# A change to a kernel

A Trainium2 kernel in raw Bass. Each change is traced through the code before it is run; then its result is given, and at the end why.

## The inputs

The reference program's inputs, by name, type and shape:

~~~text
x: float32 [2, 1024, 256]
ctx_1024: float32 [2, 64, 256]
mask_Bx1x1xS2_ff0: float32 [2, 1, 1, 64]
L0_attn_fwd_norm: float32 [256]
L0_attn_fwd_inproj: float32 [1024, 256]
L0_attn_fwd_convw: float32 [512, 4]
L0_attn_fwd_convb: float32 [512]
L0_attn_fwd_xproj: float32 [96, 512]
L0_attn_fwd_dtw: float32 [512, 64]
L0_attn_fwd_dtb: float32 [512]
L0_attn_fwd_Alog: float32 [512, 16]
L0_attn_fwd_Dp: float32 [512]
L0_attn_fwd_outproj: float32 [256, 512]
L0_attn_bwd_norm: float32 [256]
L0_attn_bwd_inproj: float32 [1024, 256]
L0_attn_bwd_convw: float32 [512, 4]
L0_attn_bwd_convb: float32 [512]
L0_attn_bwd_xproj: float32 [96, 512]
L0_attn_bwd_dtw: float32 [512, 64]
L0_attn_bwd_dtb: float32 [512]
L0_attn_bwd_Alog: float32 [512, 16]
L0_attn_bwd_Dp: float32 [512]
L0_attn_bwd_outproj: float32 [256, 512]
L0_attn_normf: float32 [256]
L0_xattn_Wq: float32 [256, 256]
L0_xattn_Wk: float32 [256, 256]
L0_xattn_Wv: float32 [256, 256]
L0_xattn_Wo: float32 [256, 256]
L0_ffn_ln1_g: float32 [256]
L0_ffn_ln1_b: float32 [256]
L0_ffn_ln2_g: float32 [256]
L0_ffn_ln2_b: float32 [256]
L0_ffn_w_qkv: float32 [256, 768]
L0_ffn_w_o: float32 [256, 256]
L0_ffn_w_gate: float32 [256, 8]
L0_ffn_w1: float32 [8, 256, 1024]
L0_ffn_b1: float32 [8, 1024]
L0_ffn_w2: float32 [8, 1024, 256]
L0_ffn_b2: float32 [8, 256]
L1_attn_norm_w: float32 [256]
L1_attn_in_proj_w: float32 [1024, 256]
L1_attn_conv_w: float32 [512, 1, 4]
L1_attn_conv_b: float32 [512]
L1_attn_x_proj_w: float32 [48, 512]
L1_attn_dt_proj_w: float32 [512, 16]
L1_attn_dt_proj_b: float32 [512]
L1_attn_A_log: float32 [512, 16]
L1_attn_D: float32 [512]
L1_attn_out_proj_w: float32 [256, 512]
L1_xattn_Wq: float32 [256, 256]
L1_xattn_bq: float32 [256]
L1_xattn_Wk: float32 [256, 256]
L1_xattn_bk: float32 [256]
L1_xattn_Wv: float32 [256, 256]
L1_xattn_bv: float32 [256]
L1_xattn_Wo: float32 [256, 256]
L1_xattn_bo: float32 [256]
L1_ffn_cn_w1: float32 [256, 256]
L1_ffn_cn_b1: float32 [256]
L1_ffn_cn_w2: float32 [256, 128]
L1_ffn_cn_b2: float32 [128]
L1_ffn_cn_w3: float32 [128, 64]
L1_ffn_cn_b3: float32 [64]
L1_ffn_cn_w4: float32 [64, 1]
L1_ffn_cn_b4: float32 [1]
L1_ffn_gc_w1: float32 [256, 128]
L1_ffn_gc_b1: float32 [128]
L1_ffn_gc_w2: float32 [128, 64]
L1_ffn_gc_b2: float32 [64]
L1_ffn_gc_w3: float32 [64, 1]
L1_ffn_gc_b3: float32 [1]
L1_ffn_adaptive_range: float32 [1]
~~~

## The kernel

This version passes the check below. Parts that the changes do not touch are left out, as marked.

~~~python
from contextlib import ExitStack
import concourse.bass as bass
from concourse import mybir
F32 = mybir.dt.float32
BF16 = mybir.dt.bfloat16
ACT = mybir.ActivationFunctionType
ALU = mybir.AluOpType
AX = mybir.AxisListType
P = 128
B, S, D = 2, 1024, 256
T = B * S
KD = D // P
CH = 512
NCH = T // CH
BCH = S // CH
EI = 512
EB = EI // P
NS = 16
# ... lines 19 to 21 left out
EPS = 1e-5
class Core:
    def __init__(self, nc, ctx, dram):
        self.nc, self.ctx, self.dram = nc, ctx, dram
# ... lines 26 to 29 left out
class Scope:
    def __init__(self, core):
        self.core, self.stack = core, ExitStack()
# ... lines 33 to 38 left out
    def __exit__(self, *what):
        self.stack.__exit__(*what)
        core = self.core
        if self.ends:
            for sem in core.cleared:
                core.nc.release_semaphore(sem)
            core.cleared = []
        for sem in self.sems:
            core.nc.gpsimd.sem_clear(sem)
        core.cleared += self.sems
    def sb(self, name, shape, dt=F32):
        return self.stack.enter_context(self.core.nc.sbuf_tensor(self.tag + name, shape, dt))
    def psum(self, name, shape, dt=F32):
        return self.stack.enter_context(self.core.nc.psum_tensor(self.tag + name, shape, dt))
    def sem(self, name):
        self.sems.append(self.core.nc.alloc_semaphore(self.tag + name))
        return self.sems[-1]
    def gather_sem(self, name):
        return self.core.nc.alloc_semaphore(self.tag + name)
# ... lines 58 to 62 left out
def start(core, consts):
    nc = core.nc
    with core.scope() as s:
        ident, ones = consts["ident"], consts["ones"]
        loaded, cleared, made = s.sem("loaded"), s.sem("cleared"), s.sem("made")
# ... lines 68 to 87 left out
def norm(core, consts, src, dst, center, weight=None, bias=None, add_to=None, prefetch=()):
# ... lines 89 to 178 left out
def own(units):
    return units - lent(units)
def mixers(core, consts, xn, res, x, runs, post, source=None):
    dram = core.dram
    CHUNKS = [(r, b, c) for r in range(len(runs)) for b in range(B) for c in range(BCH)]
# ... lines 184 to 186 left out
    with core.scope() as s:
# ... lines 188 to 201 left out
        gate = s.sb("gate", [P, EB, CH])
# ... lines 203 to 214 left out
        rows_d = core.nc.dram_tensor(f"{first}_rows", (2, 2 * NS, CH), F32, kind="Internal").ap()
# ... lines 216 to 233 left out
        product_ready, product_used, y_read, y_ready = (s.sem("product_ready"), s.sem("product_used"),
# ... lines 235 to 240 left out
        def place(kind, g, count):
            for m in range(count):
                tile[kind, g, m] = len(tile)
        for kind, count in (("x", EB), ("conv", EB), ("rows", 1), ("dt", EB)):
# ... lines 245 to 273 left out
        def _(sp):
# ... lines 275 to 277 left out
            def store_rows(g):
                w = tile["rows", g, 0]
                sp.wait_ge(work_free[w % 2], w // 2 + 1)
                sp.dma_start(rows_d[g % 2], xd[BC0:XD, :]).then_inc(stored, 16)
                sp.wait_ge(stored, 16 * (g + 1))
# ... lines 283 to 312 left out
                    reload(tile["gate", g, EB - 1], w_in[:, :, EI:2 * EI], dram[f"{name}_in"][:, :, EI:2 * EI], in_z_loaded)
# ... lines 314 to 321 left out
        def _(pe):
# ... lines 323 to 347 left out
            def conv(g, m, j):
                w, source = tile["conv", g, m], tile["x", g, m]
# ... lines 350 to 357 left out
                w = tile["gate", g, m]
# ... lines 359 to 378 left out
            def steps_of(g, m):
                w, source = tile["dt", g, m], tile["rows", g, 0]
# ... lines 381 to 557 left out
        def _(act):
# ... lines 559 to 600 left out
                w = tile["gate", g, m]
# ... lines 602 to 606 left out
                for w in (tile["gate", g, EB - 2], tile["gate", g, EB - 1]):
                    act.wait_ge(work_free[w % 2], w // 2 + 1)
                act.activation(gate[:], gate[:], ACT.Silu).then_inc(gate_ready, 1)
            def store_rows(g):
                w = tile["rows", g, 0]
                if g:
                    act.wait_ge(stored, 16 * g)
                act.wait_ge(work_ready[w % 2], w // 2 + 1)
                act.activation(xd[:], bank(w)[0:XD], ACT.Copy).then_inc(work_free[w % 2], 1)
# ... lines 616 to 640 left out
            def decay(g, i):
# ... lines 642 to 648 left out
                act.activation(psum[:, unit % SCANS, :], dt[:, g % 2, i // NS, :], ACT.Exp,
                               scale=a_neg[CHUNKS[g][0]][:, i:i + 1]).then_inc(decay_ready, 1)
# ... lines 651 to 814 left out
HD = D // H
SK = 64
QT = S // P
HB = P // HD
PAIRS = H // 2
def cross_attention(core, consts, name, x, causal):
    dram = core.dram
    with core.scope() as s:
# ... lines 823 to 843 left out
        banks = s.psum("banks", [P, 8, CH])
# ... lines 845 to 870 left out
        mixed, summed, den_log, den_ready, o_ready = (s.sem("mixed"), s.sem("summed"), s.sem("den_log"),
# ... lines 872 to 900 left out
        def _(pe):
# ... lines 902 to 1001 left out
            def shift(c, k):
# ... lines 1003 to 1023 left out
            def mix(c, k):
# ... lines 1025 to 1045 left out
                mm.then_inc(summed, 1)
# ... lines 1047 to 1082 left out
        def _(dve):
# ... lines 1084 to 1088 left out
            def scale(c):
# ... lines 1090 to 1093 left out
            def maxima(c, i):
# ... lines 1095 to 1099 left out
                dve.tensor_reduce(nmax[:, i % 2, :].rearrange("p (r h) -> p r h", r=HH),
                                  banks[:, SC:SC + HH, cs].rearrange("p r (h s) -> p r h s", s=SK),
                                  AX.X, ALU.max, negate=True).then_inc(maxed, 1)
# ... lines 1103 to 1109 left out
            def add(c, m):
                dve.wait_ge(out_ready, KD * c + m + 1)
                xs = x[:, m, at(c)]
# ... lines 1113 to 1115 left out
            dve.tensor_copy(ones_pair[:], consts["pair_mask"][:].unsqueeze(2).to_broadcast([P, 2, HD])).then_inc(made, 1)
# ... lines 1117 to 1145 left out
            for b in range(B):
                for j in range(2):
                    last = dve.tensor_scalar(
# ... lines 1149 to 1151 left out
                last.then_inc(vd_ready, 1)
# ... lines 1153 to 1171 left out
        def _(act):
# ... lines 1173 to 1182 left out
            def exp_var(c):
                act.wait_ge(log_ready, c + 1)
                act.activation(rstd[:, c % 2, :], rstd[:, c % 2, :], ACT.Exp, scale=-0.5).then_inc(rstd_ready, 1)
# ... lines 1186 to 1190 left out
            def store_nmax(c):
# ... lines 1192 to 1194 left out
                act.activation(nmax_t[:], banks[:, GB + 2, :], ACT.Copy).then_inc(nmax_ready, 1)
            def exp_scores(c, k):
                b = c // BCH
                for half in range(2):
                    act.wait_ge(shifted, 4 * c + 2 * k + half + 1)
                    if c:
                        act.wait_ge(summed, KD * (c - 1) + k + 1)
                    scores = banks[:, SC + 2 * half:SC + 2 * half + 2, :]
                    to = probs[:, k, 2 * half:2 * half + 2, :]
                    if causal:
                        act.activation(to, scores, ACT.Exp, scale=HD ** -0.5).then_inc(probs_ready, 1)
# ... lines 1206 to 1208 left out
            def invert(c, k):
                act.wait_ge(summed, KD * c + k + 1)
# ... lines 1211 to 1214 left out
                act.activation(rden[:, k, :], rden[:, k, :], ACT.Exp, scale=-1.0).then_inc(den_ready, 1)
# ... lines 1216 to 1249 left out
        def _(pool):
# ... lines 1251 to 1267 left out
            def scale(c):
# ... lines 1269 to 1273 left out
            for c in range(NCH):
# ... lines 1275 to 1282 left out
                if c + 2 < NCH:
                    scale(c + 2)
HH = 4
PARTS = 3
QPARTS, KPARTS = (0, 0, 0, 1, 1, 2), (0, 1, 2, 0, 1, 0)
STACK = len(QPARTS) * HD
VW = 32
SLOTS = 3
WEIGHT_BANKS = (2, 3, 7)
# ... lines 1292 to 1298 stand in the diff
        w_v = s.sb("w_v", [P, KD, D])
        w_o = s.sb("w_o", [P, KD, D])
        late = s.sb("late", [P, 2, P])
# ... lines 1302 to 1314 left out
        on = s.sb("on", [P, B * QT, H, HD])
        square = probs[:, 0:HH, :].rearrange("p (c k) t -> p c k t", k=KD)
        rstd = probs[:, HH:2 * HH, :].rearrange("p (c r) t -> p c r t", r=2)
        banks = s.psum("banks", [P, 8, CH])
# ... lines 1319 to 1335 left out
        scored, exp_done, pv_done, ot_copied = s.sem("scored"), s.sem("exp_done"), s.sem("pv_done"), s.sem("ot_copied")
# ... lines 1337 to 1361 left out
        def _(sp):
            sp.dma_start(lns[:], dram["lns"]).then_inc(lns_loaded, 16)
# ... lines 1364 to 1367 left out
            def store_parts(c):
                sp.wait_ge(split3, 4 * (c + 1))
                for which in range(2):
                    for part in range(PARTS):
                        for k in range(KD):
                            sp.dma_start(
                                qk_d[which, part, k * HB:(k + 1) * HB, :, c * CH:(c + 1) * CH]
                                .rearrange("h e t -> (h e) t"),
                                parts[:, c % 2, part, which * KD + k, :]).then_inc(parts_stored[c % 2], 16)
# ... lines 1377 to 1387 left out
            def store_rows(q):
                sp.wait_ge(row_ready, q + 1)
                for part in range(PARTS):
                    sp.dma_start(stack_q[STACK + part:STACK + part + 1, q % SLOTS, :, :],
                                 row[:, q % 2, part, :]).then_inc(row_stored[q % 2], 16)
# ... lines 1393 to 1406 left out
        def _(pe):
# ... lines 1408 to 1469 left out
            def turn_max(q):
# ... lines 1471 to 1475 left out
                pe.transpose(banks[0:HH * QT, 6, 0:P], umax[:, q % 2, :, :].rearrange("p j t -> p (j t)"),
                             consts["ident"][:]).then_inc(turned, 1)
            def weight_tile(q, u, j):
# ... lines 1479 to 1487 left out
                if i >= len(WEIGHT_BANKS):
                    pe.wait_ge(exp_done, i - len(WEIGHT_BANKS) + 1)
# ... lines 1490 to 1498 left out
            def mix_heads(q, u):
# ... lines 1500 to 1503 left out
                pe.wait_ge(exp_done, q * TILES + (u + 1) * HH)
# ... lines 1505 to 1575 left out
        def _(dve):
# ... lines 1577 to 1601 left out
            def maxima(q, k):
# ... lines 1603 to 1608 left out
                dve.tensor_reduce(to, banks[:, i % 2, 0:w], AX.X, ALU.max).then_inc(max_read, 1)
# ... lines 1610 to 1613 left out
            def store_row(q):
# ... lines 1615 to 1617 left out
                low = banks[0:HH * QT, 6, 0:P]
                dve.tensor_scalar(row[:, q % 2, 0, :], low, -1.0, None, ALU.mult).then_inc(row_split, 1)
# ... lines 1620 to 1627 left out
            def norm_heads(q, half):
# ... lines 1629 to 1634 left out
                dve.tensor_tensor(on[:, t0:t0 + QT // 2, g * HH:(g + 1) * HH, :], m[:, :, :, 0:HD],
                                  rden[:, half].to_broadcast([P, QT // 2, HH, HD]), ALU.mult).then_inc(misc_read, 1)
# ... lines 1637 to 1681 left out
        def _(act):
            def square_x(c):
# ... lines 1684 to 1686 left out
                act.activation(square[:, c % 2, :, :], res[:, :, tok(c)], ACT.Square).then_inc(ln_squared, 1)
            def rstd_of(c):
# ... lines 1689 to 1691 left out
                act.activation(rstd[:, c % 2, 0, :], banks[:, VARS[c], :], ACT.Ln, bias=consts["eps"][:, 1:2],
                               scale=1.0 + EPS).then_inc(h_log, 1)
                act.wait_ge(h_log, c + 1)
                act.activation(rstd[:, c % 2, 0, :], rstd[:, c % 2, 0, :], ACT.Exp, scale=-0.5).then_inc(h_rstd, 1)
# ... lines 1696 to 1700 left out
                act.activation(rstd[:, c % 2, 1, :], rstd[:, c % 2, 1, :], ACT.Exp, scale=-0.5).then_inc(res_rstd, 1)
            def split_qk(c, m):
# ... lines 1703 to 1706 left out
                act.activation(parts[:, c % 2, 0, m, :], banks[:, QK_BANKS[c][m], :], ACT.Copy,
                               scale=HD ** -0.5 if m < KD else 1.0).then_inc(split, 1)
            def cast_rest(c, m):
                i = 4 * c + m
                act.wait_ge(rest_ready, i + 1)
                act.activation(parts[:, c % 2, 1, m, :], rest[:, m % 2, :], ACT.Copy).then_inc(cast, 1)
            def store_v(t):
# ... lines 1714 to 1716 left out
                act.activation(v[:, t, :, 0:HD], banks[:, V_BANKS[t % 2], 0:D].rearrange("p (h e) -> p h e", h=H),
                               ACT.Copy).then_inc(v_free, 1)
# ... lines 1719 to 1737 left out
            def exp_tile(q, u, j):
# ... lines 1739 to 1745 left out
                act.activation(probs[:, u % 2 * HH + j, 0:w], banks[:, WEIGHT_BANKS[i % len(WEIGHT_BANKS)], 0:w], ACT.Exp)\
                   .then_inc(exp_done, 1)
            def copy_out(q, half):
# ... lines 1749 to 1751 left out
                act.activation(ot[:, half, :], banks[:, 4 + half, :], ACT.Copy).then_inc(ot_copied, 1)
# ... lines 1753 to 1761 left out
            for t2 in range(B * QT // 2):
                act.wait_ge(ot_ready, 2 * t2 + 2)
                act.activation(o[:, :, t2 * 2 * P:(t2 + 1) * 2 * P].rearrange("p k (t c) -> p t k c", t=2),
                               banks[:, t2 % 4, :].rearrange("p (t k c) -> p t k c", t=2, k=KD),
                               ACT.Copy).then_inc(ot_stored, 1)
        @block.gpsimd
        def _(pool):
# ... lines 1769 to 1773 left out
            def scale_res(c):
                pool.wait_ge(h_ready, KD * (c + 1))
                pool.wait_ge(res_rstd, c + 1)
# ... lines 1777 to 1783 stand in the diff
                for m in range(4):
                    last_part(c, m)
                scale_res(c)
# ... lines 1787 to 1792 left out
                    pool.wait_ge(ones_made, 1)
                scale_res(c)
NSL = 256
# ... lines 1796 to 1820 stand in the diff
        size_cmp = s.sb("size_cmp", [P, E, E])
# ... lines 1822 to 1836 stand in the diff
        up = banks[:, 0:4, :].rearrange("p b (f t) -> p (b f) t", f=2)
        turned = banks[:, 4:6, :].rearrange("p b (f t) -> p (b f) t", f=2)
        xs_t = banks[:, 4:6, :]
        down = banks[:, 6:8, :]
        lg = banks[:, 6, 0:NT * E].rearrange("p (t e) -> p t e", e=E)
# ... lines 1842 to 1903 stand in the diff
                    pe.wait_ge(ht_ready, t // 2 - 1)
                for k in range(KD):
                    mm = pe.transpose(turned[:, t % 4, k * P:(k + 1) * P], h[:, k, t * P:(t + 1) * P],
                                      consts["ident"][:])
# ... lines 1908 to 1911 left out
            pe.matmul(ranks, ahead[:, 0, :], by_expert, start=True, stop=True)
            pe.matmul(totals, ahead[:, 1, :], by_expert, start=True, stop=True)\
              .then_inc(counted, 1)
            pe.wait_ge(gate_ready, 1)
# ... lines 1916 to 1931 stand in the diff
                pe.wait_ge(w1_loaded[b % 2], (b // 2 + 1) * 16)
                for f in range(FB):
                    if b and f % 2 == 0:
                        pe.wait_ge(hidden_ready, (b - 1) * FB + f + 2)
# ... lines 1936 to 1939 left out
                        mm.then_inc(up_ready, 1)
            def second(b):
                pe.wait_ge(w2_loaded[b % 2], (b // 2 + 1) * 16)
# ... lines 1943 to 1948 stand in the diff
                                       hidden[:, b % 2, f, half * P:(half + 1) * P],
                                       w2[:, b % 2, f * D:(f + 1) * D],
                                       start=(f == 0), stop=(f == FB - 1))
# ... lines 1952 to 1955 left out
            for b in range(NB):
# ... lines 1957 to 1967 left out
            pe.wait_ge(xt_ready, NB)
            for t2 in range(2):
                bias(t2)
            for t in range(NT):
                pe.wait_ge(y_ready, t + 1)
# ... lines 1973 to 1978 left out
                if t % 2 and t + 4 < NT:
                    bias(t // 2 + 2)
        @block.vector
        def _(dve):
            done = [0]
            def link(ins):
                done[0] += 1
                ins.then_inc(step, 1)
# ... lines 1987 to 1992 stand in the diff
            dve.wait_ge(exp_done, 1)
# ... lines 1994 to 2008 stand in the diff
            link(dve.reciprocal(top_inv, top))
            dve.tensor_tensor(gate, kept, wide(top_inv), ALU.mult).then_inc(gate_ready, 1)
            dve.wait_ge(counted, 1)
            running = count.rearrange("p t e -> p (t e)")
            link(dve.tensor_tensor_scan(running, again[:], totals, 0.0, ALU.mult, ALU.add))
            by_tile = running.rearrange("p (e t) -> p e t", e=E)
            dve.tensor_tensor(size_cmp[:], by_tile[:, :, NT - 1:NT].to_broadcast([P, E, E]),
                              sizes[:].unsqueeze(1).to_broadcast([P, E, E]), ALU.is_gt)
# ... lines 2017 to 2022 left out
            link(dve.tensor_tensor(blocks[:, 2, :], blocks[:, 1, :], blocks[:, 0, :], ALU.subtract))
            link(dve.tensor_reduce(owner_f[:].unsqueeze(2), block_cmp[:], AX.X, ALU.add))
            dve.tensor_scalar(owner[:], owner_f[:], E - 1.0, None, ALU.min).then_inc(owner_ready, 1)
            link(dve.tensor_tensor(flat_slot, flat_slot, ranks, ALU.add))
            link(dve.scalar_tensor_tensor(out=slot[:], in0=blocks[:, 2, :].unsqueeze(2).to_broadcast([P, E, NT]),
                                          scalar=float(NSL), in1=slot[:], op0=ALU.mult, op1=ALU.add))
            by_token = slot[:].rearrange("p e t -> p t e")
            for n in range(2):
# ... lines 2031 to 2045 stand in the diff
                    dve.wait_ge(up_ready, (b - 1) * (FB // 2))
                dve.tensor_copy(xt[:, b % 2, :, :], xs_t[:, b % 2, :].rearrange("p (k t) -> p k t", k=KD))\
                   .then_inc(xt_ready, 1)
# ... lines 2049 to 2055 stand in the diff
                keep_columns(b)
# ... lines 2057 to 2074 stand in the diff
                    g = t // 4
                    dve.wait_ge(y_turned, t + 1)
                    xv = x[:, :, g * CH:(g + 1) * CH]
                    dve.tensor_tensor(xv, xv, banks[:, 2 * (g % 2):2 * (g % 2) + 2, :], ALU.add).then_inc(added, 1)
        @block.scalar
        def _(act):
            def load_second(b):
# ... lines 2082 to 2096 stand in the diff
                        act.wait_ge(up_ready, b * (FB // 2) + f // 2 + 1)
                    if f == 0 and b >= 2:
                        act.wait_ge(down_ready, b - 1)
                    act.activation(hidden[:, b % 2, f, :], up[:, f, :], ACT.Gelu_apprx_tanh,
                                   bias=w1[:, b % 2, KD * F + f:KD * F + f + 1]).then_inc(hidden_ready, 1)
# ... lines 2102 to 2125 stand in the diff
    with core.scope() as s:
        w1 = s.sb("w1", [P, KD, D])
        w2 = s.sb("w2", [P, KD, P])
        w3 = s.sb("w3", [P, 64])
# ... lines 2130 to 2148 left out
        loaded, made, step = s.sem("loaded"), s.sem("made"), s.sem("step")
# ... lines 2150 to 2155 left out
        LOADS = ((w1, "c_w1"), (w2, "c_w2"), (w3, "c_w3"), (w4, "c_w4"), (b12, "c_b12"), (b3, "c_b3"),
                 (g1, "g_w1"), (g2, "g_w2"), (gb, "g_b"), (one_each, "c_each"))
        ITEMS = CYCLES * NCH
        def part(n):
            return slice(n % NCH * CH, (n % NCH + 1) * CH)
        @block.sync
        def _(sp):
            for t, key in LOADS:
                sp.dma_start(t[:], dram[key]).then_inc(loaded, 16)
            for c in range(NCH):
                sp.wait_ge(done, c + 1)
                sp.dma_start(out[:, :, part(c)], x[:, :, part(c)]).then_inc(stored, 16)
            sp.wait_ge(stored, 16 * NCH)
        @block.tensor
        def _(pe):
# ... lines 2171 to 2186 left out
            def third(n):
# ... lines 2188 to 2190 left out
                pe.matmul(psum[0:64, 6, :], w3[:], h2[:, part(n)], start=True, stop=True).then_inc(m3, 1)
            def fourth(n):
# ... lines 2193 to 2197 left out
                pe.matmul(psum[:, 7, :], w4b[:, 1, :], h3[:, part(n)], start=True, stop=True).then_inc(m4, 1)
            pe.wait_ge(loaded, 16 * len(LOADS))
            first(0, 0)
            first(0, 1)
            pe.wait_ge(step, 1)
# ... lines 2203 to 2225 left out
        def _(act):
            def store_first(n, m):
                act.wait_ge(m1, n * KD + m + 1)
                act.activation(h1[:, m, part(n)], psum[:, 2 * (n % 2) + m, :], ACT.Gelu, bias=b12[:, m:m + 1]).then_inc(a1, 1)
            def store_second(n):
                act.wait_ge(m2, n + 1)
                act.activation(h2[:, part(n)], psum[:, 4 + n % 2, :], ACT.Gelu, bias=b12[:, 2:3]).then_inc(a2, 1)
            def store_third(n):
                act.wait_ge(m3, n + 1)
                act.activation(h3[:, part(n)], psum[0:64, 6, :], ACT.Gelu, bias=b3[:, 0:1]).then_inc(a3, 1)
            def store_fourth(n):
# ... lines 2237 to 2239 left out
                act.activation(tf[:, part(n)], psum[:, 7, :], ACT.Tanh, bias=one_each[:, 0:1], scale=0.5).then_inc(a4, 1)
            act.preload_act_table_set("gelu_and_others")
            act.wait_ge(loaded, 16 * len(LOADS))
# ... lines 2243 to 2246 left out
            act.activation(gh1[:], psum[:, 7, 0:B], ACT.Gelu, bias=gb[:, 0:1], scale=1.0 / S).then_inc(g_done, 1)
# ... lines 2248 to 2252 left out
            act.activation(gf[:], psum[:, 7, 0:B], ACT.Tanh, bias=one_each[:, 1:2], scale=0.5).then_inc(g_done, 1)
# ... lines 2254 to 2266 left out
        def _(dve):
            count = [1]
            def link(ins):
                count[0] += 1
                ins.then_inc(step, 1)
                dve.wait_ge(step, count[0])
            dve.wait_ge(loaded, 16 * len(LOADS))
            dve.tensor_scalar(one_each[:, 0:2], one_each[:, 0:2], 0.5, None, ALU.mult).then_inc(halved, 1)
            dve.tensor_copy(w4b[:], w4[:].unsqueeze(2).to_broadcast([64, 2, P])).then_inc(made, 1)
            dve.tensor_reduce(mean[:], r[:].rearrange("p k (b t) -> p k b t", b=B), AX.X, ALU.add).then_inc(step, 1)
# ... lines 2277 to 2325 left out
def layout(i):
# ... lines 2327 to 2347 left out
    a["moe_gate"] = rows(i[f + "w_gate"])
    a["moe_w1"] = np.stack([np.concatenate([rows(i[f + "w1"][e]).reshape(P, KD * F), i[f + "b1"][e].reshape(FB, P).T], 1)
                            for e in range(E)])
    a["moe_w2"] = np.stack([rows(i[f + "w2"][e]).reshape(P, FB * D) for e in range(E)])
    a["moe_b2"] = i[f + "b2"]
    a["moe_before"] = np.broadcast_to(np.tril(np.ones((E, E), np.float32), -1), (P, E, E))
    first = (np.arange(E * B * QT) % (B * QT) == 0)
# ... lines 2355 to 2360 stand in the diff
    a["c_w4"] = np.concatenate([i[g + "gc_w3"], i[g + "cn_w4"]], 1)
    a["c_b12"] = np.concatenate([cols(i[g + "cn_b1"], KD), cols(i[g + "cn_b2"], 1)], 1)
    a["c_b3"] = i[g + "cn_b3"][:, None]
    a["g_w1"], a["g_w2"] = rows(i[g + "gc_w1"]), i[g + "gc_w2"]
    gb = np.zeros((P, 2), np.float32)
# ... lines 2366 to 2371 left out
    part = np.arange(P)
    a["head_mask"] = (part[:, None] // HD == np.arange(HB)).astype(np.float32)
    a["pair_mask"] = (part[:, None] // SK == np.arange(2)).astype(np.float32)
    key = np.arange(SK)
# ... lines 2376 to 2384 left out
def program(nc, dram, out, stages=range(6)):
    with ExitStack() as ctx:
        core = Core(nc, ctx, dram)
        def sb(name, shape, dt=F32):
            return ctx.enter_context(nc.sbuf_tensor(name, shape, dt))
        x = sb("x", [P, KD, T])
        consts = {"ident": sb("ident", [P, P]), "ones": sb("ones", [P, P]),
                  "eps": sb("eps", [P, 2]), "one": sb("one", [P, 1]), "norms": sb("norms", [P, 4, KD]), "identb": sb("identb", [P, P], BF16),
                  "head_mask": sb("head_mask", [P, HB]),
                  "pair_mask": sb("pair_mask", [P, 2])}
        norms = consts["norms"]
        start(core, consts)
        if 0 in stages:
            with core.scope() as s:
                res = s.sb("res", [P, KD, T])
                xn = s.sb("xn", [P, KD, T])
                mixers(core, consts, xn, res, x, (("fwd", norms[:, 0, :], 64, False), ("bwd", norms[:, 1, :], 64, True)),
                       norms[:, 2, :], "xT")
        if 1 in stages:
            cross_attention(core, consts, "x0", x, True)
        if 2 in stages:
            with core.scope() as s:
# ... lines 2407 to 2420 stand in the diff
                xn = s.sb("xn", [P, KD, T])
                mixers(core, consts, xn, res, x, (("m1", norms[:, 3, :], 16, False),), None)
        if 4 in stages:
            cross_attention(core, consts, "x1", x, False)
        if 5 in stages:
            with core.scope() as s:
                h = s.sb("h", [P, KD, T])
# ... lines 2428 to 2435 left out
    dram = {k: nc.dram_tensor(f"in_{k}", v.shape, mybir.dt.from_np(v.dtype), kind="ExternalInput").ap()
            for k, v in arrays.items()}
# ... lines 2438 to 2442 left out
~~~

## The check

Each version is built for the chip and then run in the instruction-level simulator with its race detector on. The run must end, and the outputs must be finite and agree with the reference within bounds. A version can fail by a data race, a semaphore race, a deadlock, NaN or inf, wrong values, a read of memory that it has not written, or a refusal by the build. The simulator fills memory that was never written with NaN and refuses most reads of bytes that still belong to an earlier tile.

## Change 1, to the kernel above

~~~diff
--- before.py
+++ after.py
@@ -1292,7 +1292,7 @@
 E = 8
 F = 1024
 FB = F // P
-def self_attention(core, consts, x, h, res, lns, zero):
+def self_attention(core, consts, x, h, res, lns):
     dram = core.dram
     with core.scope() as s:
         w_qk = s.sb("w_qk", [P, KD, 2 * D])
@@ -1777,7 +1777,6 @@
                 for k in range(KD):
                     pool.tensor_tensor(res[:, k, tok(c)], res[:, k, tok(c)], rstd[:, c % 2, 1, :], ALU.mult)\
                         .then_inc(res_ready, 1)
-            pool.memset(zero[:], 0.0)
             pool.memset(v[:, :, :, HD + 1:VW], 0.0).then_inc(pads_made, 1)
             pool.memset(v[:, :, :, HD:HD + 1], 1.0).then_inc(pads_made, 1)
             for c in range(2):
@@ -1796,25 +1795,22 @@
 NB = (2 * T + E * (NSL - 1)) // NSL
 W1ROW = KD * F + FB
 W2ROW = FB * D
-RING = 8
-def experts(core, consts, h, res, x, xs_d, blank):
+NR = NB * NSL // P
+XR = 3
+def experts(core, consts, h, res, x, routing, loaded):
     dram = core.dram
     with core.scope() as s:
         NT = B * QT
-        w_gate = s.sb("w_gate", [P, KD, E])
-        b2 = s.sb("b2", [E, D])
-        before = s.sb("before", [P, E, E])
-        again = s.sb("again", [P, E * NT])
-        sizes = s.sb("sizes", [P, E])
-        order = s.sb("order", [P, NB])
-        ahead = s.sb("ahead", [P, 2, P])
+        NP = 2 * NT
+        w_gate, b2, before, again, sizes, order, ahead, iota, part = (
+            routing[key] for key in ("gate", "b2", "before", "again", "sizes", "order", "ahead", "iota", "part"))
         w1 = s.sb("w1", [P, 2, W1ROW])
         w2 = s.sb("w2", [P, 2, W2ROW])
         small = s.sb("small", [P, 8, NT, E])
         shifted, prob, rank, kept, gate, picked, mask, count = (small[:, n] for n in range(8))
         col = s.sb("col", [P, 5, NT])
         nmax, total, inv, top, top_inv = (col[:, n, :].unsqueeze(2) for n in range(5))
-        pair_cmp = s.sb("pair_cmp", [P, 2, NT, E * E])
+        pair_cmp = s.sb("pair_cmp", [P, NT, E, E])
         slot = s.sb("slot", [P, E, NT])
         blocks = s.sb("blocks", [P, 3, E])
         block_cmp = s.sb("block_cmp", [P, NB, E])
@@ -1822,15 +1818,20 @@
         owner_f = s.sb("owner_f", [P, NB])
         owner = s.sb("owner", [P, NB], mybir.dt.int32)
         place_f = s.sb("place_f", [P, 2, NT])
-        place = s.sb("place", [P, 2, NT], mybir.dt.int32)
+        high, low = s.sb("high", [P, NP]), s.sb("low", [P, NP])
+        low_hot = s.sb("low_hot", [P, NP, P], BF16)
+        high_hot = s.sb("high_hot", [P, NP, 3, NR], BF16)
+        source, empty, shift = s.sb("source", [P, NR]), s.sb("empty", [P, NR]), s.sb("shift", [P, NR])
+        token = s.sb("token", [P, NR], mybir.dt.int32)
+        target = s.sb("target", [P, NR], mybir.dt.int32)
         share = s.sb("share", [P, 2, NT])
         ht = s.sb("ht", [P, NT, D])
         gate_t = s.sb("gate_t", [E, T])
-        xs = s.sb("xs", [P, 2, 2, D])
+        xs = s.sb("xs", [P, XR, 2, D])
         xt = s.sb("xt", [P, 2, KD, NSL])
         hidden = s.sb("hidden", [P, 2, FB, NSL])
         ys = s.sb("ys", [P, 2, 2, D])
-        rows_in = s.sb("rows_in", [P, RING, 2, D])
+        rows_in = s.sb("rows_in", [P, 2, NT, D])
         half_y = s.sb("half_y", [P, 2, D])
         y = s.sb("y", [P, 4, D])
         banks = s.psum("banks", [P, 8, CH])
@@ -1842,62 +1843,64 @@
         ranks = banks[:, 6, NT * E:2 * NT * E]
         totals = banks[:, 6, 2 * NT * E:3 * NT * E]
         flat = banks[0:E, 0:4, :]
-        ys_d = core.nc.dram_tensor("moe_out_rows", (NB * NSL, D), F32, kind="Internal").ap()
-        loaded, step, exp_done, logits_ready = s.sem("loaded"), s.sem("step"), s.sem("exp_done"), s.sem("logits_ready")
+        held = banks[:, 7, 0:3 * NR].rearrange("p (v r) -> p v r", v=3)
+        ht_d = core.nc.dram_tensor("moe_in_rows", (T, D), F32, kind="Internal").ap()
+        ys_d = core.nc.dram_tensor("moe_out_rows", (2 * T + P, D), F32, kind="Internal").ap()
+        step, exp_done, logits_ready = s.sem("step"), s.sem("exp_done"), s.sem("logits_ready")
+        logits_made, logits_kept, ht_stored = s.sem("logits_made"), s.sem("logits_kept"), s.sem("ht_stored")
+        high_ready, high_done, low_ready, held_ready = (s.sem("high_ready"), s.sem("high_done"), s.sem("low_ready"),
+                                                        s.sem("held_ready"))
         turned_ready, ht_ready = s.sem("turned_ready"), s.sem("ht_ready")
         mask_ready, counted, gate_ready, flat_ready, gate_stored = (
             s.sem("mask_ready"), s.sem("counted"), s.sem("gate_ready"), s.sem("flat_ready"), s.sem("gate_stored"))
-        owner_ready, place_ready, scattered = s.sem("owner_ready"), s.sem("place_ready"), s.gather_sem("scattered")
+        owner_ready, token_ready, target_ready = s.sem("owner_ready"), s.sem("token_ready"), s.sem("target_ready")
         w1_loaded = [s.sem("w1_loaded0"), s.sem("w1_loaded1")]
         w2_loaded = [s.sem("w2_loaded0"), s.sem("w2_loaded1")]
-        xs_loaded = [s.sem("xs_loaded0"), s.sem("xs_loaded1")]
-        ys_stored = [s.sem("ys_stored0"), s.sem("ys_stored1")]
+        xs_loaded = [s.gather_sem(f"xs_loaded{n}") for n in range(XR)]
+        ys_stored = [s.gather_sem("ys_stored0"), s.gather_sem("ys_stored1")]
         xs_turned, xt_ready, up_ready, hidden_ready = (s.sem("xs_turned"), s.sem("xt_ready"), s.sem("up_ready"),
                                                        s.sem("hidden_ready"))
         down_ready, ys_ready = s.sem("down_ready"), s.sem("ys_ready")
-        gathered = [s.gather_sem(f"gathered{n}") for n in range(RING)]
+        rows_loaded = [s.sem(f"rows_loaded{c}") for c in range(NCH)]
         bias_ready, half_ready, y_ready, y_turned, added = (s.sem("bias_ready"), s.sem("half_ready"), s.sem("y_ready"),
                                                             s.sem("y_turned"), s.sem("added"))
         summed = s.sem("summed")
         block = s.block()
-        LOADS = ((w_gate, "moe_gate"), (b2, "moe_b2"), (before, "moe_before"), (again, "moe_again"),
-                 (sizes, "moe_sizes"), (order, "moe_order"), (ahead, "moe_ahead"))
+        def load_results(engine, n):
+            for parity in range(2):
+                engine.wait_ge(ys_stored[parity], (NB + 1 - parity) // 2 * 32)
+            for c in range(NCH):
+                engine.dma_start(rows_in[:, n, 4 * c:4 * c + 4, :],
+                                 ys_d[n * T + c * CH:n * T + (c + 1) * CH, :].rearrange("(t p) d -> p t d", p=P))\
+                      .then_inc(rows_loaded[c], 16)
         @block.sync
         def _(sp):
-            for t, key in LOADS:
-                sp.dma_start(t[:], dram[key]).then_inc(loaded, 16)
             def load_first(b):
                 e = sp.value_load(owner[0:1, b:b + 1], min_val=0, max_val=E - 1)
                 sp.dma_start(w1[:, b % 2, :], dram["moe_w1"][bass.ds(e, 1), :, :].rearrange("e p w -> (e p) w"))\
                   .then_inc(w1_loaded[b % 2], 16)
-            def load_rows(b):
-                sp.dma_start(xs[:, b % 2, :, :],
-                             xs_d[b * NSL:(b + 1) * NSL, :].rearrange("(s p) d -> p s d", p=P))\
-                  .then_inc(xs_loaded[b % 2], 16)
-            def store_rows(b):
-                sp.wait_ge(ys_ready, b + 1)
-                sp.dma_start(ys_d[b * NSL:(b + 1) * NSL, :].rearrange("(s p) d -> p s d", p=P),
-                             ys[:, b % 2, :, :]).then_inc(ys_stored[b % 2], 16)
+            for c in range(NCH):
+                sp.wait_ge(ht_ready, 2 * c + 2)
+                sp.dma_start(ht_d[c * CH:(c + 1) * CH, :].rearrange("(t p) d -> p t d", p=P), ht[:, 4 * c:4 * c + 4, :])\
+                  .then_inc(ht_stored, 16)
             sp.wait_ge(owner_ready, 1)
             for b in range(2):
                 load_first(b)
-            sp.wait_ge(scattered, 2 * NT * 16)
-            for b in range(2):
-                load_rows(b)
-            for b in range(NB):
-                if b + 2 < NB:
-                    sp.wait_ge(xs_turned, b + 1)
-                    load_rows(b + 2)
-                    sp.wait_ge(hidden_ready, (b + 1) * FB)
-                    load_first(b + 2)
-                store_rows(b)
+            for b in range(NB - 2):
+                sp.wait_ge(hidden_ready, (b + 1) * FB)
+                load_first(b + 2)
+            load_results(sp, 0)
         @block.tensor
         def _(pe):
-            pe.wait_ge(loaded, len(LOADS) * 16)
+            pe.wait_ge(loaded, len(routing) * 16)
+            for c in range(NCH):
+                for k in range(KD):
+                    mm = pe.matmul(flat[:, c, :], w_gate[:, k, :], h[:, k, c * CH:(c + 1) * CH],
+                                   start=(k == 0), stop=(k == KD - 1))
+                mm.then_inc(logits_made, 1)
             for t in range(NT):
-                for k in range(KD):
-                    mm = pe.matmul(lg[:, t, :], h[:, k, t * P:(t + 1) * P], w_gate[:, k, :],
-                                   start=(k == 0), stop=(k == KD - 1))
+                pe.wait_ge(logits_kept, t // 4 + 1)
+                mm = pe.transpose(lg[:, t, :], gate_t[:, t * P:(t + 1) * P], consts["ident"][0:E, 0:E])
             mm.then_inc(logits_ready, 1)
             for t in range(NT):
                 if t >= 4 and t % 2 == 0:
@@ -1916,16 +1919,24 @@
             for t in range(NT):
                 mm = pe.transpose(flat[:, t // 4, t % 4 * P:(t % 4 + 1) * P], gate[:, t, :], consts["ident"][:])
             mm.then_inc(flat_ready, 1)
+            for i in range(NP):
+                if i % 8 == 0:
+                    pe.wait_ge(low_ready, i // 8 + 1)
+                if i == 0:
+                    pe.wait_ge(high_done, 2)
+                mm = pe.matmul(held.rearrange("p v r -> p (v r)"), low_hot[:, i, :],
+                               high_hot[:, i, :, :].rearrange("p v r -> p (v r)"), start=(i == 0), stop=(i == NP - 1))
+            mm.then_inc(held_ready, 1)
             pe.wait_ge(gate_stored, 1)
             pe.wait_ge(ht_ready, NT // 2)
             def turn(b):
-                pe.wait_ge(xs_loaded[b % 2], (b // 2 + 1) * 16)
+                pe.wait_ge(xs_loaded[b % XR], (b // XR + 1) * 32)
                 if b >= 2:
                     pe.wait_ge(xt_ready, b - 1)
                 for k in range(KD):
                     for half in range(2):
                         mm = pe.transpose(xs_t[:, b % 2, k * NSL + half * P:k * NSL + (half + 1) * P],
-                                          xs[:, b % 2, half, k * P:(k + 1) * P], consts["ident"][:])
+                                          xs[:, b % XR, half, k * P:(k + 1) * P], consts["ident"][:])
                 mm.then_inc(xs_turned, 1)
             def first(b):
                 pe.wait_ge(xt_ready, b + 1)
@@ -1943,6 +1954,8 @@
                 pe.wait_ge(hidden_ready, (b + 1) * FB)
                 if b >= 2:
                     pe.wait_ge(ys_ready, b - 1)
+                elif b:
+                    pe.wait_ge(target_ready, 1)
                 for half in range(2):
                     for f in range(FB):
                         mm = pe.matmul(down[:, b % 2, half * D:(half + 1) * D],
@@ -1987,6 +2000,7 @@
                 dve.wait_ge(step, done[0])
             def wide(v):
                 return v.to_broadcast([P, NT, E])
+            dve.memset(pair_cmp[:], 0.0)
             dve.wait_ge(logits_ready, 1)
             link(dve.tensor_reduce(nmax, lg, AX.X, ALU.max, negate=True))
             link(dve.tensor_tensor(shifted, lg, wide(nmax), ALU.add))
@@ -1994,15 +2008,16 @@
             link(dve.tensor_reduce(total, prob, AX.X, ALU.add))
             link(dve.reciprocal(inv, total))
             link(dve.tensor_tensor(prob, prob, wide(inv), ALU.mult))
-            dve.wait_ge(loaded, len(LOADS) * 16)
-            pairs = [pair_cmp[:, n].rearrange("p t (i j) -> p t i j", i=E) for n in range(2)]
-            other = prob.unsqueeze(2).to_broadcast([P, NT, E, E])
-            own = prob.unsqueeze(3).to_broadcast([P, NT, E, E])
-            dve.tensor_tensor(pairs[0], other, own, ALU.is_gt)
-            link(dve.tensor_tensor(pairs[1], other, own, ALU.is_equal))
-            link(dve.tensor_tensor(pairs[1], pairs[1], before[:].unsqueeze(1).to_broadcast([P, NT, E, E]), ALU.mult))
-            link(dve.tensor_tensor(pairs[0], pairs[0], pairs[1], ALU.add))
-            link(dve.tensor_reduce(rank, pairs[0], AX.X, ALU.add))
+            dve.wait_ge(loaded, len(routing) * 16)
+            for i in range(E):
+                own = prob[:, :, i:i + 1]
+                if i:
+                    last = dve.tensor_tensor(pair_cmp[:, :, i, 0:i], prob[:, :, 0:i], own.to_broadcast([P, NT, i]), ALU.is_ge)
+                if i + 1 < E:
+                    last = dve.tensor_tensor(pair_cmp[:, :, i, i + 1:E], prob[:, :, i + 1:E],
+                                             own.to_broadcast([P, NT, E - 1 - i]), ALU.is_gt)
+            link(last)
+            link(dve.tensor_reduce(rank, pair_cmp[:], AX.X, ALU.add))
             dve.tensor_scalar(mask, rank, 1.5, None, ALU.is_lt).then_inc(mask_ready, 1)
             link(dve.scalar_tensor_tensor(out=kept, in0=rank, scalar=1.5, in1=prob, op0=ALU.is_lt, op1=ALU.mult))
             link(dve.tensor_reduce(top, kept, AX.X, ALU.add))
@@ -2031,15 +2046,32 @@
                 link(dve.scalar_tensor_tensor(out=picked, in0=rank, scalar=float(n), in1=by_token,
                                               op0=ALU.is_equal, op1=ALU.mult))
                 link(dve.tensor_reduce(place_f[:, n, :].unsqueeze(2), picked, AX.X, ALU.add))
-                dve.tensor_copy(place[:, n, :], place_f[:, n, :]).then_inc(place_ready, 1)
+            places = place_f[:].rearrange("p n t -> p (n t)")
+            link(dve.tensor_scalar(high[:], places, 1.0 / P, 0.5 / P - 0.5, ALU.mult, ALU.add))
+            link(dve.tensor_scalar(high[:], high[:], 8388608.0, None, ALU.add))
+            link(dve.tensor_scalar(high[:], high[:], -8388608.0, None, ALU.add))
+            link(dve.scalar_tensor_tensor(out=low[:], in0=high[:], scalar=-float(P), in1=places, op0=ALU.mult, op1=ALU.add))
+            dve.tensor_tensor(high_hot[:, :, 0, :], iota[:, 0:NR].unsqueeze(1).to_broadcast([P, NP, NR]),
+                              high[:].unsqueeze(2).to_broadcast([P, NP, NR]), ALU.is_equal).then_inc(high_ready, 1)
+            for i in range(0, NP, 8):
+                dve.tensor_tensor(low_hot[:, i:i + 8, :], iota[:].unsqueeze(1).to_broadcast([P, 8, P]),
+                                  low[:, i:i + 8].unsqueeze(2).to_broadcast([P, 8, P]), ALU.is_equal).then_inc(low_ready, 1)
+            dve.wait_ge(held_ready, 1)
+            link(dve.tensor_copy(source[:], held[:, 1, :]))
+            link(dve.scalar_tensor_tensor(out=source[:], in0=held[:, 2, :], scalar=float(P), in1=source[:],
+                                          op0=ALU.mult, op1=ALU.add))
+            link(dve.tensor_scalar(shift[:], source[:], T - 0.5, -float(T), ALU.is_ge, ALU.mult))
+            link(dve.tensor_tensor(shift[:], shift[:], source[:], ALU.add))
+            dve.tensor_copy(token[:], shift[:]).then_inc(token_ready, 1)
+            link(dve.tensor_scalar(empty[:], held[:, 0, :], 0.5, None, ALU.is_lt))
+            link(dve.scalar_tensor_tensor(out=source[:], in0=empty[:], scalar=part[:, 1:2], in1=source[:],
+                                          op0=ALU.mult, op1=ALU.add))
+            dve.tensor_copy(target[:], source[:]).then_inc(target_ready, 1)
             dve.wait_ge(gate_ready, 1)
             for n in range(2):
                 link(dve.scalar_tensor_tensor(out=picked, in0=rank, scalar=float(n), in1=gate,
                                               op0=ALU.is_equal, op1=ALU.mult))
                 link(dve.tensor_reduce(share[:, n, :].unsqueeze(2), picked, AX.X, ALU.add))
-            dve.wait_ge(flat_ready, 1)
-            dve.tensor_copy(gate_t[:], flat.rearrange("e c t -> e (c t)")).then_inc(gate_stored, 1)
-            dve.tensor_tensor(x[:], x[:], res[:], ALU.add).then_inc(summed, 1)
             def keep_columns(b):
                 dve.wait_ge(xs_turned, b + 1)
                 if b >= 2:
@@ -2049,7 +2081,7 @@
             def keep_rows(b):
                 dve.wait_ge(down_ready, b + 1)
                 if b >= 2:
-                    dve.wait_ge(ys_stored[b % 2], b // 2 * 16)
+                    dve.wait_ge(ys_stored[b % 2], b // 2 * 32)
                 dve.tensor_copy(ys[:, b % 2, :, :], down[:, b % 2, :].rearrange("p (s d) -> p s d", s=2))\
                    .then_inc(ys_ready, 1)
             for b in range(2):
@@ -2057,18 +2089,21 @@
             for b in range(NB):
                 if b + 2 < NB:
                     keep_columns(b + 2)
+                if 1 <= b <= KD:
+                    dve.tensor_tensor(x[:, b - 1, :], x[:, b - 1, :], res[:, b - 1, :], ALU.add).then_inc(summed, 1)
                 keep_rows(b)
-            dve.wait_ge(summed, 1)
+            dve.wait_ge(summed, KD)
             for t in range(NT):
-                dve.wait_ge(gathered[t % RING], (t // RING + 1) * 32)
+                if t % 4 == 0:
+                    dve.wait_ge(rows_loaded[t // 4], 32)
                 dve.wait_ge(bias_ready, t // 2 + 1)
                 if t >= 4:
                     dve.wait_ge(y_turned, t - 3)
-                dve.scalar_tensor_tensor(out=half_y[:, t % 2, :], in0=rows_in[:, t % RING, 0, :],
+                dve.scalar_tensor_tensor(out=half_y[:, t % 2, :], in0=rows_in[:, 0, t, :],
                                          scalar=share[:, 0, t:t + 1], in1=turned[:, t % 4, :],
                                          op0=ALU.mult, op1=ALU.add).then_inc(half_ready, 1)
                 dve.wait_ge(half_ready, t + 1)
-                dve.scalar_tensor_tensor(out=y[:, t % 4, :], in0=rows_in[:, t % RING, 1, :],
+                dve.scalar_tensor_tensor(out=y[:, t % 4, :], in0=rows_in[:, 1, t, :],
                                          scalar=share[:, 1, t:t + 1], in1=half_y[:, t % 2, :],
                                          op0=ALU.mult, op1=ALU.add).then_inc(y_ready, 1)
                 if t % 4 == 3:
@@ -2082,15 +2117,22 @@
                 e = act.value_load(owner[0:1, b:b + 1], min_val=0, max_val=E - 1)
                 act.dma_start(w2[:, b % 2, :], dram["moe_w2"][bass.ds(e, 1), :, :].rearrange("e p w -> (e p) w"))\
                   .then_inc(w2_loaded[b % 2], 16)
+            for c in range(NCH):
+                act.wait_ge(logits_made, c + 1)
+                act.activation(gate_t[:, c * CH:(c + 1) * CH], flat[:, c, :], ACT.Copy).then_inc(logits_kept, 1)
             act.wait_ge(step, 2)
             act.activation(prob, shifted, ACT.Exp).then_inc(exp_done, 1)
             for t2 in range(NT // 2):
                 act.wait_ge(turned_ready, t2 + 1)
                 act.activation(ht[:, 2 * t2:2 * t2 + 2, :], turned[:, 2 * (t2 % 2):2 * (t2 % 2) + 2, :], ACT.Copy)\
                    .then_inc(ht_ready, 1)
+            act.wait_ge(flat_ready, 1)
+            act.activation(gate_t[:], flat.rearrange("e c t -> e (c t)"), ACT.Copy).then_inc(gate_stored, 1)
             act.wait_ge(owner_ready, 1)
             for b in range(2):
                 load_second(b)
+            act.wait_ge(high_ready, 1)
+            act.activation(high_hot[:, :, 1, :], high_hot[:, :, 0, :], ACT.Copy, scale=part[:, 0:1]).then_inc(high_done, 1)
             for b in range(NB):
                 for f in range(FB):
                     if f % 2 == 0:
@@ -2102,24 +2144,34 @@
                 if 1 <= b < NB - 1:
                     act.wait_ge(down_ready, b)
                     load_second(b + 1)
+            load_results(act, 1)
         @block.gpsimd
         def _(pool):
-            pool.wait_ge(ht_ready, NT // 2)
-            pool.wait_ge(blank, 16)
-            for n in range(2):
-                pool.wait_ge(place_ready, n + 1)
-                for t in range(NT):
-                    pool.indirect_dma_start(out=xs_d, out_offset=bass.IndirectOffsetOnAxis(ap=place[:, n, t:t + 1], axis=0),
-                                            in_=ht[:, t, :], in_offset=None).then_inc(scattered, 16)
-            for b in (NB - 2, NB - 1):
-                pool.wait_ge(ys_stored[b % 2], (b // 2 + 1) * 16)
-            for t in range(NT):
-                if t >= RING:
-                    pool.wait_ge(y_ready, t - RING + 1)
-                for n in range(2):
-                    pool.indirect_dma_start(out=rows_in[:, t % RING, n, :], out_offset=None, in_=ys_d,
-                                            in_offset=bass.IndirectOffsetOnAxis(ap=place[:, n, t:t + 1], axis=0))\
-                        .then_inc(gathered[t % RING], 16)
+            def gather(b):
+                if b >= XR:
+                    pool.wait_ge(xs_turned, b - XR + 1)
+                for half in range(2):
+                    pool.indirect_dma_start(out=xs[:, b % XR, half, :], out_offset=None, in_=ht_d,
+                                            in_offset=bass.IndirectOffsetOnAxis(ap=token[:, 2 * b + half:2 * b + half + 1], axis=0))\
+                        .then_inc(xs_loaded[b % XR], 16)
+            def scatter(b):
+                pool.wait_ge(ys_ready, b + 1)
+                for half in range(2):
+                    pool.indirect_dma_start(out=ys_d,
+                                            out_offset=bass.IndirectOffsetOnAxis(ap=target[:, 2 * b + half:2 * b + half + 1], axis=0),
+                                            in_=ys[:, b % 2, half, :], in_offset=None).then_inc(ys_stored[b % 2], 16)
+            pool.wait_ge(high_ready, 1)
+            pool.tensor_tensor(high_hot[:, :, 2, :], high_hot[:, :, 0, :],
+                               iota[:, 0:NP].unsqueeze(2).to_broadcast([P, NP, NR]), ALU.mult).then_inc(high_done, 1)
+            pool.wait_ge(ht_stored, NCH * 16)
+            pool.wait_ge(token_ready, 1)
+            for b in range(XR):
+                gather(b)
+            pool.wait_ge(target_ready, 1)
+            for b in range(NB):
+                if b + XR < NB:
+                    gather(b + XR)
+                scatter(b)
 def coupling(core, consts, r, x, out):
     dram = core.dram
     CYCLES = 3
@@ -2355,6 +2407,8 @@
     a["moe_again"] = np.broadcast_to(np.where(first, np.float32(0), np.float32(1)), (P, E * B * QT))
     a["moe_sizes"] = np.broadcast_to(np.arange(E, dtype=np.float32) * NSL, (P, E))
     a["moe_order"] = np.broadcast_to(np.arange(NB, dtype=np.float32), (P, NB))
+    a["moe_iota"] = np.broadcast_to(np.arange(P, dtype=np.float32), (P, P))
+    a["moe_part"] = np.stack([np.arange(P), 2 * T + np.arange(P)], 1).astype(np.float32)
     a["moe_ahead"] = np.stack([np.triu(np.ones((P, P), np.float32), 1), np.ones((P, P), np.float32)], 1)
     g = "L1_ffn_"
     a["c_w1"], a["c_w2"], a["c_w3"] = rows(i[g + "cn_w1"]), rows(i[g + "cn_w2"]), i[g + "cn_w3"]
@@ -2407,14 +2461,13 @@
                 lns = s.sb("lns", [P, 4, KD])
                 res = s.sb("res", [P, KD, T])
                 h = s.sb("h", [P, KD, T])
-                zero = s.sb("zero", [P, D])
-                self_attention(core, consts, x, h, res, lns, zero)
-                blank = s.sem("blank")
-                rows_d = nc.dram_tensor("moe_in_rows", (NB * NSL, D), F32, kind="Internal").ap()
+                self_attention(core, consts, x, h, res, lns)
+                loaded = s.sem("loaded")
+                routing = {key: s.sb(key, dram["moe_" + key].shape)
+                           for key in ("gate", "b2", "before", "again", "sizes", "order", "ahead", "iota", "part")}
                 norm(core, consts, res, h, True, weight=lns[:, 2, :], bias=lns[:, 3, :],
-                     prefetch=[(rows_d.rearrange("(b p) d -> p b d", p=P),
-                                zero[:].unsqueeze(1).to_broadcast([P, NB * NSL // P, D]), blank)])
-                experts(core, consts, h, res, x, rows_d, blank)
+                     prefetch=[(t[:], dram["moe_" + key], loaded) for key, t in routing.items()])
+                experts(core, consts, h, res, x, routing, loaded)
         if 3 in stages:
             with core.scope() as s:
                 res = s.sb("res", [P, KD, T])
~~~

### Trace

**1. Hunks in order.**
- `self_attention`: the `zero` argument and its memset go.
- Constants: `NR = NB*NSL//P`, `XR = 3`. B·S = 2048, so NB = (4096+2040)//256 = 23, NR = 46, NT = 16, NP = 32.
- Tiles: routing tiles come from the caller. `pair_cmp` shrinks. `high`, `low`, `low_hot`, `high_hot`, `source`, `empty`, `shift`, `token` and `target` are new. `xs` gets 3 slots and `rows_in` becomes [P,2,16,256].
- `held` is bank 7, columns 0..137. DRAM gets `ht_d` and `ys_d` with 2T+P rows. Semaphores are renamed.
- SP stores `ht`, loads w1, then loads results.
- PE: logits go through `flat` and transposes into `lg`, then 32 matmuls fill `held`. `turn` and `second` get new waits.
- DVE: ranks by `is_ge`/`is_gt`, the inverse routing, the split `x+res`, reads by `rows_loaded`.
- ACT: copies `gate_t`, scales `high_hot`. Pool: third plane, gathers, scatters.
- Layout: `moe_iota`, `moe_part`. Program: `routing` is prefetched by `norm` on `loaded`.

**2. Space.** Bytes per partition:
- x, res, h: 49152. w1 16448, w2 16384, ht 16384, gate_t 8192: 106560.
- xs 6144, xt 4096, hidden 16384, ys 4096, rows_in 32768: 170048.
- half_y 2048, y 4096, small 4096, pair_cmp 4096, low_hot 8192, high_hot 8832: 201408.
- Routing 3524, consts 1364, remaining small tiles about 3568: 209864.

The Trainium skill's SBUF page gives about 208 KiB usable, 212992 bytes. About 3 KB is left for padding. The printed sum fits.

**3. Logits.** PE writes `flat[:, c, :]` in banks 0..3 and increments `logits_made`. ACT waits c+1, copies to `gate_t` and increments `logits_kept`. The transpose of tile t waits `t // 4 + 1`, so tile 15 waits 4. Each transpose is [8,128] to [128,8] in bank 6. DVE reads `lg` only after `logits_ready`. Gate transposes later overwrite banks 0..3 after `gate_ready`, which follows DVE's reads of `lg`, hence ACT's copies. ACT's second write to `gate_t` follows `flat_ready`, a later increment on PE than the transposes that read it. Ordered.

**4. Ranks.** For expert i, earlier experts count on `is_ge` and later ones on `is_gt`, matching the old tie rule. The diagonal stays 0 from the memset. `link(last)` signals on the last comparison only; the DVE is a strict FIFO, and many later linked instructions follow the memset. The reduction directly after the link waits for the final comparison. Earlier comparisons precede it in that queue. No fault is visible here.

**5. `high_hot` handshake.** DVE writes plane 0 (`high_ready`). ACT writes plane 1 with `scale=part[:, 0:1]`, Pool writes plane 2 from `iota[:, 0:NP]`, both reading plane 0. PE waits `high_done` 2, which needs both increments. `low_ready` steps 1..4 match i = 0, 8, 16, 24. Partition numbers to 127 and indices to 31 are exact in bf16. `part` and `iota` arrive under `loaded`; DVE waits all nine (144) before `high_ready`, so ACT and Pool are covered through DVE.

**6. `held` in bank 7.** It is one group with `start=(i == 0)` and 138 columns, within 512. DVE reads after `held_ready`. The next writer of bank 7 is `second(1)`, which waits `target_ready`, after the last read of `held`. Closed by `elif b: pe.wait_ge(target_ready, 1)`.

**7. Intended arithmetic.** For pair i = n·16+t, plane 1 yields p and plane 2 yields i, so `source = 128*i + p = n*T + t*128 + p`. This matches `load_results`. Subtracting T where source ≥ T gives the token. An empty slot gives token 0 and target 2T+p, within the 4224 rows of `ys_d`. The design holds if `high` is the exact quotient.

**8. Is `high` exact?** The first line gives v = place/128 + 1/256 − 0.5, then come +8388608 and −8388608, each stored in fp32.
- Middle, place = 300: v = 1.8477. At and above 2^23 the spacing is 1, so 2 results: floor(300/128) = 2. Right.
- Last, place = 5887: v = 45.496, giving 45. Right.
- place = 128: v = 0.504, giving 1. Right.
- First, place = 0: v = −0.49609375. The sum is 8388607.50390625, below 2^23, where fp32 spacing is 0.5. The nearest value is 8388607.5, so `high` = −0.5, not 0.

For places 0..31, v runs from −0.4961 to −0.2539, all nearer −0.5 than 0. At place 32, v = −0.2461 gives 0. Thus exactly places 0..31 get −0.5.

**9. Are places 0..31 used?** `ahead[:, 0]` is strictly upper triangular, so ranks start at 0. Block 0 starts at row 0 under `scalar=float(NSL)`. NB admits no slack for a 1-based slot when a block is full. Lines 2017 to 2022 are unprinted, but the previous version used these values directly as rows of an NB·NSL buffer with block b at b·256. The first nonempty expert therefore fills from place 0; with 4096 pairs, some expert has at least 512, while the first could in principle be short, yet place 0 is used in any case.

**10. Consequence.** For place 0, `high_hot[:, :, 0, :]` compares iota 0..45 with −0.5: all zero. Planes 1 and 2 are products of it, also zero. `low` becomes 64, but its product with zeros adds nothing. `held[0, :, 0]` is 0, so partition 0 of column 0 is marked empty, token 0, target 4096. The real pair's row in `ys_d` is named by no scatter. `load_results` still loads all rows 0..4095, and `ys_d` has no initial fill. Unwritten DRAM holds NaN. So the load of `rows_in` reads NaN.

**11. Loads of xs.** `gather(b)` uses slot b % 3; b = 3 waits `xs_turned` 1, and b = 22 waits 20, the turn of b = 19 in the same slot. PE waits 32 per use, b = 22: slot 1, (7+1)·32 = 256; b = 1, 4, ..., 22 is 8 uses. Matches. Scatter waits `ys_ready`. `keep_rows(2)` waits 32 on parity 0. Final: parity 0 has 12 blocks (384), parity 1 has 11 (352), matching `(NB + 1 - parity) // 2 * 32`.

**12. Do scatters overlap?** Two wholly or partly empty halves can both name rows 2T+p, and nothing orders half 0 against half 1. The Trainium skill's DMA page says DMAs on one engine are not ordered. Those rows are never read, so data is unaffected; a detector following actual rows could report it. Whether it resolves indirect rows is not shown.

**13. Weighing.** The rounding fault at places 0..31 occurs on every schedule and leaves result rows unwritten, so `load_results` should read NaN. The dump-row overlap is a possible race with uncertain detection. The NaN is the expected first failure, perhaps named as an unwritten read.

Verdict before the run: it produces NaN or inf (chance of passing: 7 in 100).

### Result

The version failed with a data race.

~~~text
RaceCondition: Single-core race (core 0)
WRITE(moe_out_rows) without proper synchronization with prior op WRITE(moe_out_rows) that updates s8_ys_stored0 to 16, but this WRITE only waited on s8_ys_stored0 >= 0 since its last clear or decrement (8 increments before that are not counted). Both are SDMA packets (numbered per (queue, engine) ring, over the whole run, in the order their producers registered them): prior is packet #8 on SWDGE queue 0 (qPoolDynamic) engine 0; current is packet #13 on SWDGE queue 0 (qPoolDynamic) engine 0: same ring (engine 0), but no packet from #8 up to (not including) #13 carries DMB or WB, and a bit on th [cut]
Prior Instruction I-18040 :  PL DMACopy out=[dt.float32@moe_out_rows_set:[[256, 4224], [1, 256]]] in=[dt.float32@s8_ys_set:[[1024, 128], [1, 256]], dt.int32@s8_target_set:[[46, 128], [1, 1]], R[Pool_last_index_18038]] queue=qPoolDynamic mode=Copy oob_is_err=True cce_op=AluOpType.bypass single_packet=False ant_dge_precooked=False  update:S[s8_ys_stored0]+=16
Current Instruction I-18057 :  PL DMACopy out=[dt.float32@moe_out_rows_set:[[256, 4224], [1, 256]]] in=[dt.float32@s8_ys_set+768:[[1024, 128], [1, 256]], dt.int32@s8_target_set+3:[[46, 128], [1, 1]], R[Pool_last_index_18055]] queue=qPoolDynamic mode=Copy oob_is_err=True cce_op=AluOpType.bypass single_packet=False ant_dge_precooked=False  update:S[s8_ys_stored1]+=16
~~~

## Trying a fix

Step 12: I-18040 scatters half 0 of block 0 by target column 0, I-18057 half 1 of block 1 by column 3; both name a row 2T+p. Column 0's empties likely stem from step 8's places 0..31. A repair needs one spare row per slot and an exact `high`.

~~~diff
--- before.py
+++ after.py
@@ -1846,5 +1846,5 @@
         held = banks[:, 7, 0:3 * NR].rearrange("p (v r) -> p v r", v=3)
         ht_d = core.nc.dram_tensor("moe_in_rows", (T, D), F32, kind="Internal").ap()
-        ys_d = core.nc.dram_tensor("moe_out_rows", (2 * T + P, D), F32, kind="Internal").ap()
+        ys_d = core.nc.dram_tensor("moe_out_rows", (2 * T + NR * P, D), F32, kind="Internal").ap()
         step, exp_done, logits_ready = s.sem("step"), s.sem("exp_done"), s.sem("logits_ready")
         logits_made, logits_kept, ht_stored = s.sem("logits_made"), s.sem("logits_kept"), s.sem("ht_stored")
@@ -2049,6 +2049,6 @@
             places = place_f[:].rearrange("p n t -> p (n t)")
             link(dve.tensor_scalar(high[:], places, 1.0 / P, 0.5 / P - 0.5, ALU.mult, ALU.add))
-            link(dve.tensor_scalar(high[:], high[:], 8388608.0, None, ALU.add))
-            link(dve.tensor_scalar(high[:], high[:], -8388608.0, None, ALU.add))
+            link(dve.tensor_scalar(high[:], high[:], 12582912.0, None, ALU.add))
+            link(dve.tensor_scalar(high[:], high[:], -12582912.0, None, ALU.add))
             link(dve.scalar_tensor_tensor(out=low[:], in0=high[:], scalar=-float(P), in1=places, op0=ALU.mult, op1=ALU.add))
             dve.tensor_tensor(high_hot[:, :, 0, :], iota[:, 0:NR].unsqueeze(1).to_broadcast([P, NP, NR]),
@@ -2067,4 +2067,7 @@
             link(dve.scalar_tensor_tensor(out=source[:], in0=empty[:], scalar=part[:, 1:2], in1=source[:],
                                           op0=ALU.mult, op1=ALU.add))
+            link(dve.scalar_tensor_tensor(out=empty[:], in0=iota[:, 0:NR], scalar=float(P), in1=empty[:],
+                                          op0=ALU.mult, op1=ALU.mult))
+            link(dve.tensor_tensor(source[:], source[:], empty[:], ALU.add))
             dve.tensor_copy(target[:], source[:]).then_inc(target_ready, 1)
             dve.wait_ge(gate_ready, 1)
~~~

An empty slot of column r now targets 2T + 128r + p, at most 9983 of 9984 rows, so no two scatters share a row. With 12582912 both sides of the sum have spacing 1, and places 0..31 give 0. `step` gains two linked counts; its printed outside wait is early, for 2. SBUF is unchanged. The remaining risk is a fault that the first stop hid, such as numeric error or another race. Chance of passing: 86 in 100.

The patched version passed the check.

The run confirms that with a spare row per slot the scatters pass without an added wait. It bears out that the detector goes by the rows named. The larger constant was not run alone, so its share is unproven, and the patched version was not run on a chip. The patch cures the shared rows and gives up no overlap and no part of the change; it costs DRAM, as `ys_d` grows from 4224 to 9984 rows, and two more linked DVE instructions before `target_ready`.

## Why change 1 failed

Issue on one ring does not order two writes; that stands in the message and on the Trainium skill's DMA page. Before the change each row was written once, by plain stores of `b * NSL:(b + 1) * NSL`.

For the second fault, adding 8388608.0 rounds to whole numbers only if the sum stays at or above 2^23.

On a chip the shared dump rows harm nothing, since `load_results` reads rows 0..4095 only. The rounding fault would leave result rows unwritten, though no run shows it alone.

The trace in hindsight. Steps 12 and 13 went wrong. Step 12 found the shared rows, but said only that a detector "could report it", and step 13 called this "a possible race with uncertain detection". That the rows are never read was allowed to lower its rank, though the check fails on unordered accesses.

The printed sizes made a shared row certain. There are 46·128 = 5888 slots and 4096 pairs, so 1792 are empty. If each expert's pairs fill its blocks in order, at most 8 blocks are partly filled, and 128 empties in each would explain only 1024. Hence some block has more than 128: its second half is wholly empty and its first half has an empty slot at the same p, with no wait between the two scatters.

Step 12 also looked only at the two halves of a block and did not ask about neighbouring blocks, where the reported pair lies. The scatters precede `load_results`, so the race comes before any NaN.

Steps 8 to 10 found a second fault by arithmetic, and the patched version does not have it. The NaN that they foretell was not seen in a run.

To carry over. When indirect scatters send unused slots to dump rows, count the slots against the rows and check that scatters with no wait for the earlier one's completion between them never name the same row. Rows that nobody reads still count for the race detector.
